# A change to a kernel

A Trainium2 kernel in raw Bass. Each change is traced through the code before it is run; then its result is given, and at the end why.

## The inputs

The reference program's inputs, by name, type and shape:

~~~text
x: float32 [64, 256, 256]
adj: int32 [64, 256, 256]
L0_gnn_W: float32 [256, 256]
L0_gnn_a: float32 [512, 1]
L0_ffn_W_in: float32 [256, 1160]
L0_ffn_conv_w: float32 [640, 4]
L0_ffn_conv_b: float32 [640]
L0_ffn_dt_bias: float32 [8]
L0_ffn_A_log: float32 [8]
L0_ffn_D: float32 [8]
L0_ffn_norm_w: float32 [512]
L0_ffn_W_out: float32 [512, 256]
L0_ffn_W_lin: float32 [256, 256]
L0_ffn_b_lin: float32 [256]
L1_gnn_adj: float32 [1]
L1_gnn_weight: float32 [4, 256, 256]
L1_gnn_bias: float32 [256]
L1_ffn_gate_w: float32 [256, 8]
L1_ffn_gate_b: float32 [8]
L1_ffn_w1: float32 [8, 256, 1024]
L1_ffn_b1: float32 [8, 1024]
L1_ffn_w2: float32 [8, 1024, 256]
L1_ffn_b2: float32 [8, 256]
~~~

## The kernel

This version passes the check below. Parts that the changes do not touch are left out, as marked.

~~~python
from contextlib import ExitStack
import concourse.bass as bass
from concourse import mybir
ALU = mybir.AluOpType
ACT = mybir.ActivationFunctionType
F32 = mybir.dt.float32
BF16 = mybir.dt.bfloat16
I32 = mybir.dt.int32
F32R = mybir.dt.float32r
AX = mybir.AxisListType
# ... lines 11 to 17 stand in the diff
        return
    eng.wait_ge(sem, n)
class Chain:
# ... lines 21 to 24 left out
    def link(self, eng, ins, b, carrier=None):
        self.n += 1
        assert self.n <= self.per
        ins.then_inc(self.sem, 1)
        eng.wait_ge(self.sem, b * self.per + self.n)
        if carrier:
            carrier(eng)
    def end(self):
        assert self.n == self.per, self.n
def graph_mamba_moe(nc, io, out):
    x_d, xt_d, adj_d, adjt_d = io["x"], io["xT"], io["adj"], io["adjT"]
    NB, N, D = x_d.shape
    T = N // P
    DK = D // P
    DIN = io["L0_ffn_W_out"].shape[0]
    H = io["L0_ffn_D"].shape[0]
    HD = DIN // H
    XB = DIN // P
    CONVC = io["L0_ffn_conv_w"].shape[0]
    TAPS = io["L0_ffn_conv_w"].shape[1]
    NS = (CONVC - DIN) // 2
    CB = CONVC // P
    R = io["L1_gnn_weight"].shape[0]
    E = io["L1_ffn_gate_w"].shape[1]
# ... lines 49 to 52 left out
    SLOTS = E * CAP
# ... lines 54 to 57 left out
    SPARE = TILES * GROUP
# ... lines 59 to 62 left out
    WUP = D // P * FF + FB
    WDN = FB * D + D
    GX = D + E
# ... lines 66 to 73 stand in the diff
        def sb(name, shape, dt=F32):
# ... lines 75 to 94 stand in the diff
        ones_row = sb("ones_row", [P, N])
        mhalf = sb("mhalf", [P, T])
        BEATS = 384
# ... lines 98 to 100 left out
        WS = GX + 2 + E
        w_gc = sb("w_gc", [P, DK, WS])
        w_in = sb("w_in", [P, DK, 2 * DIN + 2 * NS + H])
# ... lines 104 to 108 left out
        a_neg = sb("a_neg", [P, 2])
# ... lines 110 to 121 left out
        base = sb("base", [P, E])
# ... lines 123 to 130 left out
        adj = pair("adj_sb", I32, N)
        adjt = pair("adjt_sb", I32, N)
# ... lines 133 to 144 left out
        xs = sb("xs", [P, XB, N])
        zs = sb("zs", [P, XB, N])
        bT, cT = sb("bT", [NS, N]), sb("cT", [NS, N])
        dt_abs, dt_exp, dt_ln = sb("dt_abs", [P, N]), sb("dt_exp", [P, N]), sb("dt_ln", [P, N])
        dt_pos, dt, dA, cs = sb("dt_pos", [P, N]), sb("dt", [P, N]), sb("dA", [P, N]), sb("cs", [P, N])
# ... lines 150 to 156 stand in the diff
            "p (i k d) -> p i k d", i=2, k=DK)
        y, y2 = sb("y", [P, XB, N]), sb("y2", [P, XB, N])
        y2h, y2s = sb("y2h", [P, 2, N]), sb("y2s", [P, N])
        x2, x2b = pair("x2", F32, GX), pair("x2b", F32, GX)
# ... lines 161 to 167 left out
        row = sb("row", [P, T, ROW])
        lg, lg2, ge, eq, rv = (sb(n_, [P, GT, E]) for n_ in ("lg", "lg2", "ge", "eq", "rv"))
        oh = sb("oh", [P, GT, E])
        ohb = sb("ohb", [P, GT, E], BF16)
        cum, cumo, limo = (sb(n_, [P, GT, E]) for n_ in ("cum", "cumo", "limo"))
        lmax, gsum, grec, gmax, rmax, prb, slot1, lm, kept, tr1, df, kd = (
            sb(n_, [P, GT]) for n_ in
            ("lmax", "gsum", "grec", "gmax", "rmax", "prb", "slot1", "lm", "kept", "tr1", "df", "kd"))
        prk = sb("prk", [P, GT, 2])
        slot = sb("slot", [P, GT], I32)
        tid = sb("tid", [P, GT], I32)
# ... lines 179 to 211 left out
        built, rows_named, built_v, a_exp, a_ready = map(sem, ("built", "rows_named", "built_v", "a_exp", "a_ready"))
# ... lines 213 to 220 left out
        ch1, ch1b, ch2, ch3, ch4, chr_ = (Chain(sem(n_), k_) for n_, k_ in
# ... lines 222 to 231 left out
        g_made, g_ready, x_turned, xdt_ready, expo_made, decay_ready, m_ready, y_made = map(
            sem, ("g_made", "g_ready", "x_turned", "xdt_ready", "expo_made", "decay_ready",
                  "m_ready", "y_made"))
# ... lines 235 to 247 left out
        owner_ready, w_row_ready, rowi_ready, idr_in, idr_ready, ids_turned, ids_ready = map(
            sem, ("owner_ready", "w_row_ready", "rowi_ready", "idr_in", "idr_ready", "ids_turned", "ids_ready"))
# ... lines 250 to 255 stand in the diff
            return a.rearrange("(h o) -> h o", o=1)
        gb = io["L1_ffn_gate_b"].partition_broadcast(P)
# ... lines 258 to 304 left out
        def carry(eng):
            sites[0] += 1
            beat = beats[:, sites[0] % BEATS:sites[0] % BEATS + 1]
            if eng is pool_engine[0]:
                return nc.gpsimd.tensor_tensor(beat, mhalf[:, 0:1], mhalf[:, 0:1], ALU.mult)
            else:
                nc.vector.memset(beat, 0.0)
# ... lines 312 to 350 left out
        def _(sp):
# ... lines 352 to 355 left out
            def step(b1_, b2_, b3_, turn_):
# ... lines 357 to 362 left out
                if b2_ is not None:
                    need(sp, masks_ready, b2_)
                    sp.dma_start(adjt[:], adjt_v[b2_]).then_inc(adjt_in, 16)
                if b3_ is not None:
                    sp.wait_ge(x3_ready, b3_ + 1)
                    sp.dma_start(x3_v[b3_], row[:, :, 0:D]).then_inc(x3_out, 16)
                    sp.wait_ge(rstd_ready[3], b3_ + 1)
                    sp.dma_start(rows_v[b3_][:, :, 0:GX + 2], row[:, :, 0:GX + 2]).then_inc(rows_out, 16)
# ... lines 371 to 376 left out
        def _(pool):
            gp = nc.gpsimd
            pool_engine[0] = pool
            gp.memset(ones_row[:], 1.0)
            gp.memset(mhalf[:], -0.5)
            gp.memset(onesb[:], 1.0)
# ... lines 383 to 397 stand in the diff
            gp.iota(tokf[:], [[P, GT]], base=-GB * N, channel_multiplier=1, allow_small_or_imprecise_dtypes=True)
            gp.iota(tile_no[:], [[1, TILES]], base=0, channel_multiplier=0, allow_small_or_imprecise_dtypes=True)
            gp.iota(part_no[:], [[0, 1]], base=0, channel_multiplier=1, allow_small_or_imprecise_dtypes=True)
            gp.iota(steps[:], [[GROUP, TE]], base=0, channel_multiplier=0, allow_small_or_imprecise_dtypes=True)
            gp.iota(ids_init[:], [[1, (SLOTS + SPARE) // P]], base=NT,
                    channel_multiplier=(SLOTS + SPARE) // P).then_inc(built, 1)
            pool.wait_ge(built, 2)
            pool.dma_start(ids_d[0:SLOTS + SPARE, :].rearrange("(p f) o -> p (f o)", p=P), ids_init[:]).then_inc(ids_set, 16)
            def rsqrt(i, b):
                pool.wait_ge(var_ready[i], b + 1)
                gp.tensor_tensor(rstd[i][:], ve[i][:], mhalf[:], ALU.pow).then_inc(rstd_ready[i], 1)
            def place(g):
                pool.wait_ge(slot_ready, g + 1)
                carry(pool)
                for t in range(GT):
                    gp.indirect_dma_start(
                        ids_d, bass.IndirectOffsetOnAxis(slot[:, t:t + 1], 0), tid[:, t:t + 1], None,
                    ).then_inc(ids_out, 16)
            def edge_masks(first, last):
                for r in range(first, last):
                    ins = gp.tensor_scalar(masks[:, :, r, :], adjt[:], float(r + 1), None, ALU.is_equal)
                return ins
            def step(b1_, b2_, b3_, turn_):
# ... lines 421 to 436 left out
                if b1_ is not None:
# ... lines 438 to 440 left out
                    gp.tensor_scalar(noedge[:], adj[:], 0.0, NEG_BIG, ALU.is_le, ALU.mult).then_inc(noedge_ready, 1)
# ... lines 442 to 463 left out
                if b2_ is not None:
# ... lines 465 to 470 left out
                    gp.tensor_tensor(y2s[:], y2h[:, 0, :], y2h[:, 1, :], ALU.add).then_inc(y2s_ready, 1)
# ... lines 472 to 505 left out
            gp.indirect_dma_start(idr, None, ids_v, bass.IndirectOffsetOnAxis(rowi[:], 0)).then_inc(idr_in, 16)
# ... lines 507 to 517 left out
            for n in range(TILES):
                if n >= 1 and n + 1 < TILES:
                    pool.wait_ge(hid_ready, FB * n)
                    carry(pool)
                    fetch_up(n + 1)
                    pool.wait_ge(sum_ready, n)
                    carry(pool)
# ... lines 525 to 533 left out
        def _(act):
            def copy(dst, src):
                return nc.scalar.activation(dst, src, ACT.Copy)
            def tap(c, b):
                src = bank[6][:, 0:N] if c == XB else bank[3 + c // 2][:, (c % 2) * N:(c % 2 + 1) * N]
                return nc.scalar.activation(conv[:, c, :], src, ACT.Identity, bias=conv_b[:, c:c + 1],
                                            scale=conv_w[:, c, TAPS - 1:TAPS])
            act.dma_start(xT[:], xt_v[0]).then_inc(xt_in, 16)
# ... lines 542 to 547 stand in the diff
                act.wait_ge(h_made, 4 * b + i + 1)
                copy(hT[:, d, 512 * c:512 * (c + 1)], bank[6 + c][:, :]).then_inc(hT_ready, 1)
            def step(b1_, b2_, b3_, turn_):
# ... lines 551 to 554 left out
                if b2_ is not None:
                    if is_first(b2_):
                        act.wait_ge(mix_in, 16 * len(mix_loads))
                        nc.scalar.activation(a_neg[:, 0:1], a_log[:], ACT.Exp).then_inc(a_exp, 1)
                    act.wait_ge(proj_made, 5 * b2_ + 1)
                    need(act, dt_ready, b2_)
                    v = bank[6][:, N:2 * N]
                    nc.scalar.activation(dt_abs[:], v, ACT.Abs, bias=dt_b[:]).then_inc(dt_act, 1)
                    act.wait_ge(dt_act, 3 * b2_ + 1)
                    nc.scalar.activation(dt_exp[:], dt_abs[:], ACT.Exp, scale=-1.0).then_inc(dt_act, 1)
                    need(act, xs_ready, b2_)
# ... lines 566 to 572 left out
                if b3_ is not None:
                    act.wait_ge(xn2_ready, b3_ + 1)
                    need(act, h_made, 4 * b3_)
                    copy(xp[0][:], xn2[:]).then_inc(part_a, 1)
                if b2_ is not None:
                    act.wait_ge(dt_act, 3 * b2_ + 2)
                    nc.scalar.activation(dt_ln[:], dt_exp[:], ACT.Ln, bias=1.0).then_inc(dt_act, 1)
# ... lines 580 to 593 left out
                if b2_ is not None:
                    act.wait_ge(proj_made, 5 * b2_ + 4)
                    need(act, yz_ready, 2 * b2_)
# ... lines 597 to 599 left out
                if b2_ is not None:
                    act.wait_ge(conv_ready, 9 * b2_ + 3)
                    need(act, g_made, b2_)
                    nc.scalar.activation(bT[:], conv[0:NS, XB, :], ACT.Silu)
                    nc.scalar.activation(cT[:], conv[NS:P, XB, :], ACT.Silu).then_inc(bc_ready, 1)
                    act.wait_ge(conv_ready, 9 * b2_ + 9)
                    need(act, yd_ready, 2 * b2_)
                    nc.scalar.activation(xs[:], conv[:, 0:XB, :], ACT.Silu).then_inc(xs_ready, 1)
                    act.wait_ge(proj_made, 5 * b2_ + 5)
                    nc.scalar.activation(zs[:, 2:4, :], bank[2][:, :], ACT.Silu).then_inc(zs_ready, 1)
                if b1_ is not None:
                    act.wait_ge(s2_made, b1_ + 1)
                    need(act, e_ready, b1_)
                    for t in range(T):
                        ins = nc.scalar.activation(z[:, t, :], bank[7][:, 0:N], ACT.Identity, bias=s12[:, t, 0:1])
# ... lines 615 to 644 stand in the diff
                        act.wait_ge(proj_made, 5 * b2_ + 5)
                    copy(xn1T[:], bank[5][:, :]).then_inc(xn1T_ready, 1)
                if b2_ is not None:
                    need(act, y2s_ready, b2_)
# ... lines 649 to 657 left out
            def turn(n):
                for k in range(DK):
                    act.wait_ge(xg_turned, DK * n + k + 1)
                    ins = copy(xgT[:, k, :], bank[6 + k][:, 0:GROUP])
                ins.then_inc(xgT_ready, 1)
            def body(n, q, half, lap):
                act.wait_ge(up_in[q % 2], 16 * (half + 1))
                for f in range(FB):
                    act.wait_ge(up_made, FB * n + f + 1)
                    if f == 0 and not (isinstance(n, int) and n == 0):
                        need(act, down_made, TG * n)
                    nc.scalar.activation(hid(f), bank[f % 4][:, 0:GROUP], ACT.Relu,
                                         bias=b1[q % 2][:, f:f + 1]).then_inc(hid_ready, 1)
                if not (isinstance(n, int) and n == TILES - 1):
                    turn(n + 1)
            turn(0)
            tiles(act, body)
        @block.vector
        def _(dve):
            v = nc.vector
# ... lines 678 to 699 stand in the diff
                ins = v.scalar_tensor_tensor(w_gc[:, k, GX + 2:WS], bank[6][:, 0:E], -1.0 / D, gate_w[:, k, :], ALU.mult,
                                             ALU.add)
            ins.then_inc(gwc_ready, 1)
            dve.wait_ge(w_sum_made, 1)
            for k in range(DK):
                ins = v.scalar_tensor_tensor(w_gc[:, k, 0:D], bank[4][:, 0:D], -1.0 / D, w_gat[:, k, 0:D], ALU.mult,
                                             ALU.add)
# ... lines 707 to 711 left out
            carry(dve)
            for i in range(2):
                for k in range(DK):
                    v.tensor_tensor_reduce(junk[:, i, k, :], w_gc[:, k, 0:D], a_bc[:, i, :], 1.0, 0.0, ALU.mult,
                                           ALU.add, w_gc[:, k, GX + i:GX + i + 1])
            dve.wait_ge(gat_more_ready, 1)
            dve.wait_ge(more_sum_made, 1)
            for k in range(DK):
                ins = v.scalar_tensor_tensor(w_gc[:, k, D:GX], bank[4][:, D:GX], -1.0 / D, w_gat[:, k, D:GX], ALU.mult,
                                             ALU.add)
            ins.then_inc(w_gc_ready, 1)
            def deviation(i, src, chain, b):
                for t in range(T):
                    ins = v.bn_stats(stats[i][:, t, :], src[:, t, 0:D])
                chain.link(dve, ins, b, carry)
                for t in range(T):
                    ins = v.bn_aggr(mv[i][:, t, :], stats[i][:, t, :])
                chain.link(dve, ins, b)
                v.tensor_scalar(ve[i][:], mv[i][:, :, 1], EPS, None, ALU.add).then_inc(var_ready[i], 1)
            def normalise(i, dst, src, done, b):
                dve.wait_ge(rstd_ready[i], b + 1)
                for t in range(T):
                    ins = v.tensor_scalar(dst[:, t, :], src[:, t, 0:D], mv[i][:, t, 0:1], rstd[i][:, t:t + 1],
                                          ALU.subtract, ALU.mult)
                ins.then_inc(done, 1)
            def taps(blocks, b):
                first = {XB: 0, 0: 3, 2: 6}[blocks[0]]
                for k in range(1, TAPS):
                    for c in blocks:
                        src = bank[6][:, 0:N] if c == XB else bank[3 + c // 2][:, (c % 2) * N:(c % 2 + 1) * N]
                        ins = v.scalar_tensor_tensor(conv[:, c, k:N], src[:, 0:N - k], conv_w[:, c, TAPS - 1 - k:TAPS - k],
                                                     conv[:, c, k:N], ALU.mult, ALU.add)
                    ins.then_inc(conv_ready, 1)
# ... lines 745 to 753 stand in the diff
                chr_.start()
                dve.wait_ge(lg_in, GB * g + GB)
                lk(v.tensor_reduce(lmax[:], lg[:], AX.X, ALU.max))
                v.tensor_tensor(lg2[:], lg[:], three(lmax), ALU.subtract).then_inc(lg_ready, 1)
                dve.wait_ge(ge_ready, g + 1)
                v.tensor_reduce(gsum[:], ge[:], AX.X, ALU.add)
                lk(v.tensor_reduce(gmax[:], ge[:], AX.X, ALU.max))
                v.reciprocal(grec[:], gsum[:])
                lk(v.tensor_tensor(eq[:], ge[:], three(gmax), ALU.is_equal))
# ... lines 763 to 765 left out
                need(dve, cum_made, g)
                v.tensor_tensor(ohb[:], rev[:], three(rmax), ALU.is_equal).then_inc(oh_ready, 1)
                v.tensor_tensor(oh[:], rev[:], three(rmax), ALU.is_equal)
                need(dve, ids_out, 16 * GT * g)
                lk(v.tensor_scalar(tokf[:], tokf[:], float(GB * N), None, ALU.add))
                v.tensor_copy(tid[:], tokf[:])
                v.tensor_scalar(tr1[:], tokf[:], float(SLOTS + SPARE + 1), None, ALU.add)
            def counts(g):
                lk = lambda ins: chr_.link(dve, ins, g)
# ... lines 775 to 777 left out
                v.tensor_tensor(base[:], base[:], bank[7][:, GT * E:(GT + 1) * E], ALU.add).then_inc(base_ready, 1)
# ... lines 779 to 791 left out
            def remainder(b):
                dve.wait_ge(part_a, b + 1)
                v.tensor_tensor(xp[1][:], xn2[:], xp_hi, ALU.subtract).then_inc(part_v, 1)
            def step(b1_, b2_, b3_, turn_):
# ... lines 796 to 802 left out
                if b2_ is not None:
# ... lines 804 to 806 left out
                    v.tensor_scalar(dt_pos[:], bank[6][:, N:2 * N], dt_b[:], 0.0, ALU.add, ALU.max)
# ... lines 808 to 810 left out
                if b2_ is not None:
# ... lines 812 to 814 left out
                    if is_first(b2_):
                        dve.wait_ge(w_proj_made, 1)
                        for k in range(2):
# ... lines 818 to 831 stand in the diff
                    v.scalar_tensor_tensor(cs3[:], cs_m[:], less_mid[:], cs_r[:], ALU.mult,
                                           ALU.add).then_inc(cs_ready, 1)
                if b1_ is not None:
# ... lines 835 to 837 left out
                    ch1.link(dve, ins, b1_, carry)
                    dve.wait_ge(noedge_ready, b1_ + 1)
                    carry(dve)
                    for t in range(T):
                        ins = v.tensor_tensor_reduce(e[:, t, :], z[:, t, :], noedge[:, t, :], 1.0, -3e38, ALU.add,
                                                     ALU.max, emax[:, t:t + 1])
                    ch1.link(dve, ins, b1_)
# ... lines 845 to 850 left out
                if is_first(b2_):
                    dve.wait_ge(more_made, 1)
                    v.tensor_copy(w_rel[:, :, :, D:GX], bank[6][:, REL:REL + R * DK * E].rearrange(
                        "p (r k e) -> p r k e", r=R, k=DK))
# ... lines 855 to 865 stand in the diff
                if g_ is not None:
                    slots(g_)
                if b2_ is not None:
                    weigh(range(0, 2), b2_)
                if b1_ is not None:
                    dve.wait_ge(prob_ready, 2 * b1_ + 2)
                    ch1.link(dve, v.reciprocal(rsum[:], esum[:]), b1_)
# ... lines 873 to 884 left out
                    for t in range(T):
                        ins = v.scalar_tensor_tensor(x1[:, t, :], bank[t][:, 0:GX], rsum[:, t:t + 1],
                                                     x[:, t, :], ALU.mult, ALU.add)
# ... lines 888 to 894 left out
                if b2_ is not None:
                    for u in range(2):
                        dve.wait_ge(y_made, 2 * b2_ + 1 + u)
                        for j in (2 * u, 2 * u + 1):
                            ins = v.scalar_tensor_tensor(y[:, j, :], xs[:, j, :], d_col[:, j:j + 1],
                                                         bank[2 + u][:, (j % 2) * N:(j % 2 + 1) * N], ALU.mult,
                                                         ALU.add)
# ... lines 902 to 905 left out
                if b3_ is not None:
                    dve.wait_ge(gy_made, b3_ + 1)
# ... lines 908 to 914 stand in the diff
                    best_expert(g_)
                elif b3_ is not None:
                    dve.wait_ge(x3_ready, b3_ + 1)
                    deviation(3, row[:, :, 0:D], ch4, b3_)
                if b2_ is not None:
                    dve.wait_ge(out_made, b2_ + 1)
                    v.tensor_scalar(ve[4][:], bank[5][:, 0:T], 1.0 / DIN, EPS, ALU.mult, ALU.add).then_inc(var_ready[4], 1)
                if g_ is not None and b3_ is not None:
                    dve.wait_ge(x3_ready, b3_ + 1)
                    deviation(3, row[:, :, 0:D], ch4, b3_)
                if b2_ is not None:
# ... lines 926 to 928 left out
                    for t in range(T):
                        ins = v.scalar_tensor_tensor(x2[:, t, :], bank[(4, 2)[t]][:, 0:GX], rstd[4][:, t:t + 1],
                                                     x1b[:, t, :], ALU.mult, ALU.add)
# ... lines 932 to 967 left out
            v.tensor_scalar(w_row[:], owner[:], part_no[:], None, ALU.add).then_inc(w_row_ready, 1)
# ... lines 969 to 982 left out
            def body(n, q, half, lap):
# ... lines 984 to 1004 left out
                v.tensor_tensor(yo[i], yo[i], xg[q][:, :, 0:D], ALU.add).then_inc(yo_ready, 1)
# ... lines 1006 to 1008 left out
        def _(pe):
            mm, turn = nc.tensor.matmul, nc.tensor.transpose
# ... lines 1011 to 1045 left out
            def relate(t, relations):
                for r in relations:
                    for d in range(DK):
                        ins = mm(bank[6 + t][:, 0:GX], hT[:, d, r * N + t * P:r * N + (t + 1) * P],
                                 w_rel[:, r, d, :], start=r == 0 and d == 0, stop=r == R - 1 and d == DK - 1)
                return ins
            def count(g):
                pe.wait_ge(oh_ready, g + 1)
                mm(bank[7][:, 0:E], triub[:], ohb[:, 0, :], start=True, stop=True)
                mm(bank[7][:, E:(GT + 1) * E], onesb[:], ohb[:, 0:1, :].broadcast_to([P, GT, E]), start=True,
                   stop=False, skip_group_check=True)
                mm(bank[7][:, E:GT * E], triub[:], ohb[:, 1:GT, :], start=False, stop=False, skip_group_check=True)
                for j in range(1, GT):
                    ins = mm(bank[7][:, (j + 1) * E:(GT + 1) * E], onesb[:],
                             ohb[:, j:j + 1, :].broadcast_to([P, GT - j, E]), start=False, stop=j == GT - 1,
                             skip_group_check=True)
                ins.then_inc(cum_made, 1)
            def expo(heads, b):
                pe.wait_ge(cs_ready, b + 1)
                for h in heads:
                    if h == 0:
                        pe.wait_ge(zs_ready, 2 * b + 2)
                    elif h == 1:
# ... lines 1069 to 1088 stand in the diff
            def step(b1_, b2_, b3_, turn_):
                if b2_ is not None:
                    if is_first(b2_):
                        pe.wait_ge(mix_in, 16 * len(mix_loads))
                    pe.wait_ge(xn1T_ready, b2_ + 1)
                    need(pe, yd_ready, 2 * b2_)
                    if b3_ is not None:
                        need(pe, x3_ready, b3_)
                    project(bank[6][:, 0:N], DIN + DIN)
                    for k in range(DK):
                        ins = mm(bank[6][:, N:2 * N], w_dt[:, k, :], xn1T[:, k, :], start=k == 0, stop=k == DK - 1)
                    ins.then_inc(proj_made, 1)
                    for u in range(2):
                        if u == 1:
                            need(pe, x2_ready, b2_)
# ... lines 1104 to 1125 left out
                if b3_ is not None:
# ... lines 1127 to 1133 left out
                    for d in range(DK):
                        for c in range(2):
# ... lines 1136 to 1141 left out
                            for part in range(2):
                                if d == 0 and c == 0 and part == 1:
                                    pe.wait_ge(part_v, b3_ + 1)
                                for t in range(T):
                                    ins = mm(bank[6 + c][:, :], xp[part][:, t, d * P:(d + 1) * P],
# ... lines 1147 to 1153 left out
                if b1_ is not None:
# ... lines 1155 to 1157 left out
                    for t in range(T):
                        ins = mm(bank[7][:, t * P:(t + 1) * P], s12[:, t, 1:2].broadcast_to([P, P]), identf[:],
                                 start=True, stop=True)
                    ins.then_inc(s2_made, 1)
                if b3_ is not None:
                    relate(0, range(2, R))
                if b2_ is not None:
# ... lines 1165 to 1180 stand in the diff
                    for c in range(XB):
                        for k in range(DK):
                            mm(bank[6][:, PROJ + c * E:PROJ + (c + 1) * E], w_outT[:, k, c * P:(c + 1) * P],
                               w_lin[:, k, D:GX], start=k == 0, stop=k == DK - 1)
                    pe.wait_ge(rel_in, 16 * len(rel_loads))
                    for r in range(R):
                        for i in range(DK):
                            for k in range(DK):
                                j = REL + (r * DK + i) * E
# ... lines 1190 to 1195 stand in the diff
                    relate(1, range(0, 2))
                if b1_ is not None:
                    pe.wait_ge(wh_ready, b1_ + 1)
                    for t in range(T):
                        pe.wait_ge(prob_ready, 2 * b1_ + t + 1)
                        for k in range(T):
                            ins = turn(bank[0][:, k * N + t * P:k * N + (t + 1) * P], prob[:, t, k * P:(k + 1) * P],
                                       identf[:])
                    ins.then_inc(prob_turned, 1)
                if is_first(b1_):
                    pe.wait_ge(w_out_scaled, 1)
                    for k in range(DK):
                        for c in range(XB):
                            ins = turn(bank[2 + k][:, c * P:(c + 1) * P], w_out[:, c, k * P:(k + 1) * P], identf[:])
                    ins.then_inc(w_out_turned, 1)
                    for i in range(DK):
                        for k in range(DK):
                            mm(bank[6][:, (3 + i) * E:(4 + i) * E], w_linT[:, k, i * P:(i + 1) * P], gwc[:, k, :],
                               start=k == 0, stop=k == DK - 1)
                    for i in range(2):
                        for k in range(DK):
                            ins = mm(bank[6][:, (5 + i) * E:(6 + i) * E], b_cols[:, i, k:k + 1].broadcast_to([P, P]),
# ... lines 1218 to 1224 stand in the diff
                    for t in range(T):
                        for k in range(T):
                            ins = mm(bank[t][:, 0:GX], probT[:, k, t * P:(t + 1) * P], wh[:, k, :],
                                     start=k == 0, stop=k == T - 1)
                    ins.then_inc(hp_made, 1)
                if b2_ is not None:
                    expo(range(4, H), b2_)
                if b3_ is not None:
                    relate(1, range(2, 3))
                if b1_ is not None and not is_last(b1_):
# ... lines 1235 to 1241 stand in the diff
                            for i in range(2):
                                h = 2 * j + i
                                ins = mm(bank[2 + j // 2][HD * i:HD * (i + 1), (j % 2) * N + t * P:(j % 2 + 1) * N],
                                         xdt[:, t, h * HD:(h + 1) * HD], decay[:, h, first:past], start=t == 0,
                                         stop=True, skip_group_check=t == 1)
                        if j % 2:
                            ins.then_inc(y_made, 1)
# ... lines 1249 to 1253 left out
                for t in range(T):
                    if b2_ is not None:
                        for j in range(XB):
                            if t == 0 and j % 2 == 0:
                                pe.wait_ge(yz_ready, 2 * b2_ + 1 + j // 2)
                            ins = mm(bank[(4, 2)[t]][:, 0:GX], y[:, j, t * P:(t + 1) * P], w_proj[:, j, :],
# ... lines 1260 to 1322 left out
def kernel(**inputs):
# ... lines 1324 to 1342 left out
    for name, a in given.items():
        arrays[f"in_{name}"] = a
        io[name] = nc.dram_tensor(f"in_{name}", a.shape, mybir.dt.from_np(a.dtype), kind="ExternalInput").ap()
# ... lines 1346 to 1352 left out
~~~

## The check

Each version is built for the chip and then run in the instruction-level simulator with its race detector on. The run must end, and the outputs must be finite and agree with the reference within bounds. A version can fail by a data race, a semaphore race, a deadlock, NaN or inf, wrong values, a read of memory that it has not written, or a refusal by the build. The simulator fills memory that was never written with NaN and refuses most reads of bytes that still belong to an earlier tile.

## Change 1, to the kernel above

~~~diff
--- before.py
+++ after.py
@@ -11,7 +11,7 @@
 P = 128
 EPS = 1e-5
 NEG_BIG = -9000000000000000.0
-NEG_MASK = -1e30
+TINY, MASKED = 2.0 ** -120, -2.0 ** 60
 SLOPE = 0.2
 def need(eng, sem, n):
     if isinstance(n, int) and n <= 0:
@@ -66,8 +66,9 @@
     ROW = GX + 4
     assert T == 2 and DK == 2 and XB == 4 and CB == XB + 1 and H == 2 * XB and 2 * NS == P
     assert R == 4 and E == 8 and CAP % GROUP == 0 and NT % GROUP == 0 and D % P == 0 and TILES <= P and NB % GB == 0 and NB >= 3 * GB
-    EXPO = (2, 5, 3, 4)
+    EXPO = (2, 3, 4, 5)
     TRI = N + P
+    GW = TRI + T * H
     ctx = ExitStack()
     with ctx:
         ctx.enter_context(nc.allow_non_contiguous_dma(reason="a few small vectors, one value to a partition"))
@@ -75,20 +76,22 @@
             return ctx.enter_context(nc.sbuf_tensor(name, shape, dt))
         def sem(name):
             return ctx.enter_context(nc.semaphore(name))
-        bank = [ctx.enter_context(nc.psum_tensor(f"bank{i}", [P, 512], F32)) for i in range(6)]
-        bank67 = ctx.enter_context(nc.psum_tensor("bank67", [P, 2, 512], F32))
-        bank += [bank67[:, i, :] for i in range(2)]
+        banks = ctx.enter_context(nc.psum_tensor("bank", [P, 8, 512], F32))
+        bank = [banks[:, i, :] for i in range(8)]
         rows_d = nc.dram_tensor("token_rows", [NT, ROW], F32, kind="Internal").ap()
         ids_d = nc.dram_tensor("slot_ids", [SLOTS + SPARE + NT, 1], I32, kind="Internal").ap()
         identf = sb("identf", [P, P])
-        identb = sb("identb", [P, P], BF16)
         onesb = sb("onesb", [P, P], BF16)
         triub = sb("triub", [P, P], BF16)
-        negmask = sb("negmask", [P, P], BF16)
         sel = sb("sel", [P, H // 4, P], BF16)
         selneg = sb("selneg", [P, H // 4, N], BF16)
         row_no = sb("row_no", [P, 1], I32)
-        row_head, row_quad, row_part = (sb(n_, [P, 1], I32) for n_ in ("row_head", "row_quad", "row_part"))
+        row_head, row_quad, row_part, row_mark = (sb(n_, [P, 1], I32) for n_ in
+                                                  ("row_head", "row_quad", "row_part", "row_mark"))
+        mark, named, used, minus_used, spare = (sb(n_, [P, 1]) for n_ in ("mark", "named", "used", "minus_used", "spare"))
+        raise_by, mask_by, first_mark, low, again = (sb(n_, [P, 1]) for n_ in
+                                                     ("raise_by", "mask_by", "first_mark", "low", "again"))
+        factors = sb("factors", [P, N])
         head_off = sb("head_off", [P, 1])
         mine, mine_neg = sb("mine", [P, H // 4]), sb("mine_neg", [P, H // 4])
         less_hi, less_mid = sb("less_hi", [P, 1]), sb("less_mid", [P, 1])
@@ -150,7 +153,8 @@
         cs3 = sb("cs3", [P, N], BF16)
         cs_h, cs_r, cs_m = sb("cs_h", [P, N], BF16), sb("cs_r", [P, N]), sb("cs_m", [P, N], BF16)
         xdt = pair("xdt", F32, DIN)
-        g = sb("g", [P, TRI + T * H])
+        place_no, marked = dt_abs[:], dt_exp[:, 0:P]
+        g, causal = sb("g", [P, GW]), sb("causal", [P, GW])
         dtT = g[:, TRI:TRI + T * H].rearrange("p (t h) -> p t h", t=T)
         decay = sb("decay", [P, H, TRI])
         junk = decay[:, :, :].rearrange("p h n -> p (h n)")[:, 0:2 * DK * D].rearrange(
@@ -250,6 +254,7 @@
         xgn_ready, xg_turned, xgT_ready, up_made, hid_ready, down_made, sum_ready, yo_ready = map(
             sem, ("xgn_ready", "xg_turned", "xgT_ready", "up_made", "hid_ready", "down_made", "sum_ready", "yo_ready"))
         che, chp = Chain(sem("dve_expert"), 5), Chain(sem("dve_plan"), 10)
+        expo_banks = banks[:, 2:4, :], banks[:, 4:6, :]
         def by_tile(a):
             return a.rearrange("(t p) d -> p t d", p=P)
         def col(a):
@@ -383,15 +388,16 @@
             gp.memset(prk[:], 0.0)
             for a, v in ((cpos, 1e4), (cneg, -1e4), (czero, 0.0)):
                 gp.memset(a[:], v)
-            gp.memset(negmask[:], 0.0)
-            gp.memset(identb[:], 0.0)
+            gp.memset(causal[:], 1.0)
             gp.memset(identf[:], 0.0).then_inc(built, 1)
             pool.wait_ge(built, 1)
-            for a in (identf, identb):
-                gp.affine_select(a[:], a[:], [[-1, P]], ALU.not_equal, 1.0, base=0, channel_multiplier=1)
+            gp.affine_select(identf[:], identf[:], [[-1, P]], ALU.not_equal, 1.0, base=0, channel_multiplier=1)
             gp.affine_select(triub[:], onesb[:], [[1, P]], ALU.is_ge, 0.0, base=0, channel_multiplier=-1)
-            gp.affine_select(negmask[:], negmask[:], [[1, P]], ALU.is_ge, NEG_MASK, base=0, channel_multiplier=-1)
+            for first in (0, N):
+                gp.affine_select(causal[:, first:first + P], causal[:, first:first + P], [[1, P]], ALU.is_ge, 0.0, base=0,
+                                 channel_multiplier=-1)
             gp.iota(row_no[:], [[0, 1]], base=0, channel_multiplier=1)
+            gp.iota(place_no, [[0, T], [1, P]], base=0, channel_multiplier=0, allow_small_or_imprecise_dtypes=True)
             gp.iota(base[:], [[CAP, E]], base=0, channel_multiplier=0, allow_small_or_imprecise_dtypes=True)
             gp.iota(lim[:], [[0, GT], [CAP, E]], base=CAP, channel_multiplier=0, allow_small_or_imprecise_dtypes=True)
             gp.iota(rev[:], [[0, GT], [-1, E]], base=E, channel_multiplier=0, allow_small_or_imprecise_dtypes=True)
@@ -542,6 +548,12 @@
             def gate_exponents(g):
                 act.wait_ge(lg_ready, g + 1)
                 nc.scalar.activation(ge[:], lg2[:], ACT.Exp).then_inc(ge_ready, 1)
+            def exponentials(j, b):
+                act.wait_ge(expo_made, 8 * b + 2 * j + 2)
+                if j == 0:
+                    need(act, y_made, 2 * b)
+                nc.scalar.activation(decay[:, 2 * j:2 * j + 2, :], expo_banks[j % 2][:, :, 0:TRI],
+                                     ACT.Exp).then_inc(decay_ready, 1)
             def h_part(i, b):
                 d, c = i // 2, i % 2
                 need(act, gy_made, b)
@@ -615,30 +627,26 @@
                     ins.then_inc(z_ready, 1)
                     need(act, hp_made, b1_)
                     need(act, x1_ready, b1_)
-                    for t in range(T):
-                        copy(x[:, t, D:GX], bank[t][:, GX + 2:WS])
+                    copy(x[:, :, D:GX], banks[:, 0:T, GX + 2:WS])
+                    for t in range(T):
                         ins = nc.scalar.activation(wh[:, t, :], bank[t][:, 0:GX], ACT.Copy, scale=rstd[0][:, t:t + 1])
                     ins.then_inc(wh_ready, 1)
                 nc.scalar.preload_act_table(ACT.Exp)
-                if b2_ is not None:
-                    act.wait_ge(g_made, b2_ + 1)
-                    need(act, m_ready, 4 * b2_)
-                    copy(g[:], bank[5][:, 0:TRI + T * H]).then_inc(g_ready, 1)
                 if b1_ is not None:
                     act.wait_ge(e_ready, b1_ + 1)
                     need(act, prob_turned, b1_)
                     for t in range(T):
                         nc.scalar.activation(prob[:, t, :], e[:, t, :], ACT.Exp, bias=nmax[:, t:t + 1],
                                              accum_out=esum[:, t:t + 1]).then_inc(prob_ready, 1)
+                if b2_ is not None:
+                    exponentials(0, b2_)
+                if b1_ is not None:
                     act.wait_ge(prob_turned, b1_ + 1)
                     need(act, hp_made, b1_)
                     copy(probT[:], bank[0][:, :]).then_inc(probT_ready, 1)
                 if b2_ is not None:
-                    for h in range(H):
-                        act.wait_ge(expo_made, 8 * b2_ + h + 1)
-                        if h == 0:
-                            need(act, y_made, 2 * b2_)
-                        nc.scalar.activation(decay[:, h, :], bank[EXPO[h % 4]][:, 0:TRI], ACT.Exp).then_inc(decay_ready, 1)
+                    for j in range(1, H // 2):
+                        exponentials(j, b2_)
                 if b1_ is not None:
                     act.wait_ge(xn1_turned, b1_ + 1)
                     if b2_ is not None:
@@ -678,22 +686,48 @@
             dve.wait_ge(built, 2)
             v.tensor_scalar(row_head[:], row_no[:], H - 1, None, ALU.bitwise_and)
             v.tensor_scalar(row_quad[:], row_no[:], 5, None, ALU.logical_shift_right)
+            v.tensor_scalar(row_mark[:], row_no[:], 31, 2, ALU.bitwise_and, ALU.logical_shift_left)
             v.tensor_scalar(row_part[:], row_no[:], 3, 3, ALU.logical_shift_right,
                             ALU.bitwise_and).then_inc(rows_named, 1)
             dve.wait_ge(rows_named, 1)
-            v.tensor_tensor(head_off[:], row_head[:], row_quad[:], ALU.subtract)
-            v.tensor_scalar(less_hi[:], row_part[:], 1.0, -1.0, ALU.is_ge, ALU.mult)
-            v.tensor_scalar(less_mid[:], row_part[:], 2.0, -1.0, ALU.is_ge, ALU.mult).then_inc(rows_named, 1)
+            v.tensor_copy(mark[:], row_mark[:])
+            v.tensor_scalar(named[:], row_part[:], 3.0, None, ALU.is_lt)
+            v.tensor_tensor(head_off[:], row_head[:], row_quad[:], ALU.subtract).then_inc(rows_named, 1)
             dve.wait_ge(rows_named, 2)
+            carry(dve)
             for u in range(H // 4):
-                v.tensor_scalar(mine[:, u:u + 1], head_off[:], 4.0 * u, None, ALU.is_equal)
-                ins = v.tensor_scalar(mine_neg[:, u:u + 1], head_off[:], 4.0 * u, -1.0, ALU.is_equal, ALU.mult)
+                ins = v.tensor_scalar(mine[:, u:u + 1], head_off[:], 4.0 * u, named[:], ALU.is_equal, ALU.mult)
             ins.then_inc(rows_named, 1)
             dve.wait_ge(rows_named, 3)
+            v.tensor_scalar(mine_neg[:], mine[:], -1.0, None, ALU.mult)
+            v.tensor_tensor(used[:], mine[:, 0:1], mine[:, 1:2], ALU.add).then_inc(rows_named, 1)
+            dve.wait_ge(rows_named, 4)
+            v.tensor_scalar(minus_used[:], used[:], -1.0, None, ALU.mult)
+            v.tensor_scalar(spare[:], used[:], -1.0, 1.0, ALU.mult, ALU.add).then_inc(rows_named, 1)
+            dve.wait_ge(rows_named, 5)
+            carry(dve)
+            v.tensor_scalar(less_hi[:], row_part[:], 1.0, minus_used[:], ALU.is_ge, ALU.mult)
+            v.tensor_scalar(less_mid[:], row_part[:], 2.0, minus_used[:], ALU.is_ge, ALU.mult)
+            v.tensor_scalar(first_mark[:], mark[:], 0.0, spare[:], ALU.is_equal, ALU.mult)
+            v.tensor_scalar(raise_by[:], spare[:], 1.0 / TINY, None, ALU.mult)
+            v.tensor_scalar(low[:], spare[:], TINY, None, ALU.mult)
+            v.tensor_scalar(mask_by[:], spare[:], MASKED, None, ALU.mult).then_inc(rows_named, 1)
+            dve.wait_ge(rows_named, 6)
+            carry(dve)
+            v.tensor_tensor(again[:], used[:], first_mark[:], ALU.add)
+            v.tensor_scalar(marked, place_no[:, 0:P], mark[:], mask_by[:], ALU.is_lt, ALU.mult)
+            v.tensor_scalar(factors[:], place_no, mark[:], raise_by[:], ALU.is_equal, ALU.mult).then_inc(rows_named, 1)
+            dve.wait_ge(rows_named, 7)
             carry(dve)
             for u in range(H // 4):
                 v.tensor_scalar(sel[:, u, :], ones_row[:, 0:P], mine[:, u:u + 1], None, ALU.mult)
-                v.tensor_scalar(selneg[:, u, :], ones_row[:], mine_neg[:, u:u + 1], None, ALU.mult)
+                v.tensor_scalar(selneg[:, u, 0:P], marked, mine_neg[:, u:u + 1], None, ALU.add)
+                v.tensor_scalar(selneg[:, u, P:N], ones_row[:, P:N], mine_neg[:, u:u + 1], None, ALU.mult)
+            v.tensor_scalar(factors[:], factors[:], 1.0, None, ALU.max).then_inc(rows_named, 1)
+            dve.wait_ge(rows_named, 8)
+            v.tensor_tensor(factors[:, 0:1], first_mark[:], low[:], ALU.max)
+            v.tensor_scalar(factors[:, P:P + 1], again[:], TINY, None, ALU.max).then_inc(rows_named, 1)
+            dve.wait_ge(rows_named, 9)
             dve.wait_ge(gat_in, 16 * len(gat_loads))
             dve.wait_ge(gate_sum_made, 1)
             for k in range(DK):
@@ -745,9 +779,10 @@
                     dve.wait_ge(conv_ready, 9 * b + first + k)
             def weigh(pairs, b):
                 for j in pairs:
-                    dve.wait_ge(decay_ready, 8 * b + 2 * j + 2)
-                    v.tensor_tensor(decay[:, 2 * j:2 * j + 2, :], decay[:, 2 * j:2 * j + 2, :],
-                                    g[:, 0:TRI].unsqueeze(1).broadcast_to([P, 2, TRI]), ALU.mult).then_inc(m_ready, 1)
+                    dve.wait_ge(decay_ready, 4 * b + j + 1)
+                    v.scalar_tensor_tensor(decay[:, 2 * j:2 * j + 2, :], decay[:, 2 * j:2 * j + 2, :], 1.0,
+                                           g[:, 0:TRI].unsqueeze(1).broadcast_to([P, 2, TRI]), ALU.min,
+                                           ALU.mult).then_inc(m_ready, 1)
             def best_expert(g):
                 lk = lambda ins: chr_.link(dve, ins, g)
                 three = lambda a: a[:].unsqueeze(2).broadcast_to([P, GT, E])
@@ -818,14 +853,14 @@
                             ins = v.tensor_copy(w_proj[:, 2 * k:2 * k + 2, 0:D], bank[6 + k].rearrange("p (c d) -> p c d", d=D))
                         ins.then_inc(w_proj_ready, 1)
                         dve.wait_ge(a_exp, 1)
-                        v.tensor_scalar(a_neg[:, 1:2], a_neg[:, 0:1], -1.0, None, ALU.mult).then_inc(a_ready, 1)
+                        v.tensor_scalar(a_neg[:, 1:2], a_neg[:, 0:1], minus_used[:], None, ALU.mult).then_inc(a_ready, 1)
                         dve.wait_ge(a_ready, 1)
                     dve.wait_ge(dt_act, 3 * b2_ + 3)
                     ins = v.tensor_tensor(dt[:], dt_pos[:], dt_ln[:], ALU.add)
                     ins.then_inc(dt_ready, 1)
                     dve.wait_ge(dt_ready, b2_ + 1)
                     ch2.link(dve, v.tensor_scalar(dA[:], dt[:], a_neg[:, 1:2], None, ALU.mult), b2_)
-                    ch2.link(dve, v.tensor_tensor_scan(cs[:], ones_row[:], dA[:], 0.0, ALU.mult, ALU.add), b2_)
+                    ch2.link(dve, v.tensor_tensor_scan(cs[:], factors[:], dA[:], 1.0, ALU.mult, ALU.add), b2_)
                     ch2.link(dve, v.tensor_copy(cs_h[:], cs[:]), b2_)
                     ch2.link(dve, v.scalar_tensor_tensor(cs_r[:], cs_h[:], less_hi[:], cs[:], ALU.mult, ALU.add), b2_)
                     ch2.link(dve, v.tensor_copy(cs_m[:], cs_r[:]), b2_)
@@ -855,11 +890,13 @@
                     v.tensor_copy(w_proj[:, :, D:GX], bank[6][:, PROJ:PROJ + XB * E].rearrange(
                         "p (c e) -> p c e", c=XB)).then_inc(more_ready, 1)
                 if b2_ is not None:
+                    dve.wait_ge(g_made, b2_ + 1)
+                    v.tensor_tensor(g[:], bank[3][:, 0:GW], causal[:], ALU.mult).then_inc(g_ready, 1)
                     dve.wait_ge(g_ready, b2_ + 1)
                     for t in range(T):
                         dve.wait_ge(x_turned, 2 * b2_ + t + 1)
                         ins = v.tensor_tensor(xdt[:, t, :].rearrange("p (h c) -> p h c", h=H),
-                                              bank[3 + t][:, :].rearrange("p (h c) -> p h c", h=H),
+                                              bank[4 + t][:, :].rearrange("p (h c) -> p h c", h=H),
                                               dtT[:, t, :].unsqueeze(2).broadcast_to([P, H, HD]), ALU.mult)
                         ins.then_inc(xdt_ready, 1)
                 g_ = to_slot(turn_)
@@ -908,7 +945,7 @@
                     dve.wait_ge(x2b_ready, b3_ + 1)
                     need(dve, x3_out, 16 * b3_)
                     need(dve, rows_out, 16 * b3_)
-                    ins = v.tensor_tensor(row[:, :, 0:GX], bank67[:, :, 0:GX], x2b[:], ALU.add)
+                    ins = v.tensor_tensor(row[:, :, 0:GX], banks[:, 6:8, 0:GX], x2b[:], ALU.add)
                     ins.then_inc(x3_ready, 1)
                 g_ = to_route(turn_)
                 if g_ is not None:
@@ -1069,20 +1106,20 @@
                         pe.wait_ge(g_ready, b + 1)
                     elif h in (2, 3):
                         pe.wait_ge(xdt_ready, 2 * b + h - 1)
-                    else:
-                        pe.wait_ge(decay_ready, 8 * b + h - 3)
-                    mm(bank[EXPO[h % 4]][:, :].rearrange("p (s l) -> p s l", s=T)[:, :, 0:P], identb[:],
-                       negmask[:].unsqueeze(1).broadcast_to([P, T, P]), start=True, stop=True)
+                    elif h % 2 == 0:
+                        pe.wait_ge(decay_ready, 4 * b + h // 2 - 1)
+                    q, u = h % 4, h // 4
+                    mm(bank[EXPO[q]][:, 0:N], sel[32 * q:32 * q + 32, u, :], cs3[32 * q:32 * q + 32, :],
+                       start=True, stop=False, skip_group_check=True)
+                for h in heads:
+                    q, u = h % 4, h // 4
+                    mm(bank[EXPO[q]][:, N:TRI], sel[32 * q:32 * q + 32, u, :], cs3[32 * q:32 * q + 32, P:N],
+                       start=True, stop=False, skip_group_check=True)
                 for first, width, s, l in ((0, N, 0, 0), (N, TRI - N, P, P)):
                     for h in heads:
                         q, u = h % 4, h // 4
-                        mm(bank[EXPO[q]][:, first:first + width], sel[32 * q:32 * q + 3 * H, u, :],
-                           cs3[32 * q:32 * q + 3 * H, l:N], start=False, stop=False, skip_group_check=True)
-                for first, width, s, l in ((0, N, 0, 0), (N, TRI - N, P, P)):
-                    for h in heads:
-                        q, u = h % 4, h // 4
-                        ins = mm(bank[EXPO[q]][:, first:first + width], cs3[32 * q:32 * q + 3 * H, s:s + P],
-                                 selneg[32 * q:32 * q + 3 * H, u, 0:width], start=False, stop=True,
+                        ins = mm(bank[EXPO[q]][:, first:first + width], cs3[32 * q:32 * q + 32, s:s + P],
+                                 selneg[32 * q:32 * q + 32, u, 0:width], start=False, stop=True,
                                  skip_group_check=True)
                         if s:
                             ins.then_inc(expo_made, 1)
@@ -1165,16 +1202,16 @@
                     pe.wait_ge(dt_ready, b2_ + 1)
                     pe.wait_ge(zs_ready, 2 * b2_ + 1)
                     pe.wait_ge(bc_ready, b2_ + 1)
-                    mm(bank[5][:, 0:N], bT[:, 0:P], cT[:], start=True, stop=True)
-                    mm(bank[5][:, N:TRI], bT[:, P:N], cT[:, P:N], start=True, stop=True)
-                    for t in range(T):
-                        ins = turn(bank[5][:, TRI + t * H:TRI + (t + 1) * H], dt[0:H, t * P:(t + 1) * P],
+                    mm(bank[3][:, 0:N], bT[:, 0:P], cT[:], start=True, stop=True)
+                    mm(bank[3][:, N:TRI], bT[:, P:N], cT[:, P:N], start=True, stop=True)
+                    for t in range(T):
+                        ins = turn(bank[3][:, TRI + t * H:TRI + (t + 1) * H], dt[0:H, t * P:(t + 1) * P],
                                    identf[0:H, 0:H])
                     ins.then_inc(g_made, 1)
                     pe.wait_ge(xs_ready, b2_ + 1)
                     for t in range(T):
                         for c in range(XB):
-                            ins = turn(bank[3 + t][:, c * P:(c + 1) * P], xs[:, c, t * P:(t + 1) * P], identf[:])
+                            ins = turn(bank[4 + t][:, c * P:(c + 1) * P], xs[:, c, t * P:(t + 1) * P], identf[:])
                         ins.then_inc(x_turned, 1)
                 if is_first(b2_):
                     pe.wait_ge(lin_more_ready, 1)
@@ -1190,6 +1227,8 @@
                                 ins = mm(bank[6][:, j:j + E], w_relT[:, r, k, i * P:(i + 1) * P], gwc[:, k, :],
                                          start=k == 0, stop=k == DK - 1)
                     ins.then_inc(more_made, 1)
+                if b2_ is not None:
+                    expo(range(0, 2), b2_)
                 if b3_ is not None:
                     if b1_ is not None:
                         pe.wait_ge(z_ready, b1_ + 1)
@@ -1218,7 +1257,7 @@
                                      gwc[:, k, :], start=k == 0, stop=k == DK - 1)
                     ins.then_inc(lin_more_made, 1)
                 if b2_ is not None:
-                    expo(range(0, 4), b2_)
+                    expo(range(2, 4), b2_)
                 if b1_ is not None:
                     pe.wait_ge(probT_ready, b1_ + 1)
                     pe.wait_ge(wh_ready, b1_ + 1)
@@ -1235,7 +1274,7 @@
                     attend(0, b1_ + 1)
                     attend(1, b1_ + 1).then_inc(wh_made, 1)
                 if b2_ is not None:
-                    pe.wait_ge(decay_ready, 8 * b2_ + 8)
+                    pe.wait_ge(decay_ready, 4 * b2_ + 4)
                     for j in range(XB):
                         pe.wait_ge(m_ready, 4 * b2_ + j + 1)
                         for t, first, past in ((0, 0, N), (1, N, TRI)):
~~~

### Trace

1. The hunks in order.
 - Constants: `NEG_MASK` goes; `TINY, MASKED` arrive.
 - `EXPO` becomes (2,3,4,5); `GW` = TRI + T*H.
 - The PSUM tensors become one `banks` [P,8,512]; `identb` and `negmask` go; small [P,1] columns and `factors` [P,N] arrive.
 - `place_no` and `marked` alias `dt_abs` and `dt_exp`; `causal` [P,GW] arrives.
 - `expo_banks` pairs banks 2-3 and 4-5.
 - Pool builds `causal` and `place_no`.
 - Act gets `exponentials`, two heads an instruction; Act's `copy(g...)` goes.
 - DVE builds step rows under `rows_named` 1 to 9.
 - `weigh` waits on `decay_ready` in fours and clips at 1.0.
 - `a_neg` and the scan take the new columns.
 - DVE makes `g` from bank 3; x turns move to banks 4 and 5.
 - `row` reads `banks[:, 6:8]`.
 - `expo` loses the mask matmul, uses 32 rows and starts two regions; it is called for 0-1, 2-3 and 4-7.
 - `y` waits for `decay_ready` 4b+4.

2. Pool setup. `causal` is memset before `identf`'s increment, and `pool.wait_ge(built, 1)` precedes the selects. Columns 0:128 and 256:384 become l>=s triangles; the rest stays 1. DVE reads `place_no` after `dve.wait_ge(built, 2)`, whose second increment is on a later Pool iota; each core takes its instructions in turn. Closed by that wait.

3. DVE columns. For p=33: head 1, quad 1, part 0, so `mine[:,0]`=1, `used`=1, `spare`=0. For p=32: head_off=-1, so spare, mark 0, `first_mark`=1. For p=34: mark 8, spare. For p=24: part 3, `named`=0, hence spare. Each stage that reads a previous column follows a `rows_named` wait, 1 through 9, one increment each; the count agrees. `marked` and `place_no` have been read by waits 7 and 8, before DVE can start the normalisation that leads to Act's `dt_abs`.

4. The scan. Does a spare row become a step? Row p=34: `factors[0]`=2^-120, `factors[8]`=2^120, `factors[128]`=2^-120, `factors[136]`=2^120, others 1. From initial 1.0 with dA=0 it gives TINY, then 1 from place 8, TINY at 128, 1 from 136. A used row has `factors[0]`=max(0,0)=0, so it starts at dA, and `factors[128]`=max(1,TINY)=1. Correct. `a_neg` times `minus_used` gives zero in spare rows, and `less_hi`, `less_mid` are zero there, so `cs3` keeps the step.

5. The mask. `selneg` holds -2^60 where place < mark. The product with `cs3[s]` is -2^60 when l < mark <= s, and about -2^-60 when both lie below the mark. Used rows leave marks out, so the largest uncovered gap is 8 places; there s>l leaves a positive exponent. `ALU.min` with 1.0 and the zero of `causal` remove it. Even an exp overflow would be clipped before the product, though its intermediate inf depends on unseen inputs.

6. Semaphores of `expo`. h=0 waits `zs_ready` 2b+2 (bank 2), h=1 `g_ready` (bank 3), h=2 and 3 `xdt_ready` 2b+1 and 2b+2 (banks 4, 5). h=4 waits `decay_ready` 4b+1 (pair 2-3 read), h=6 waits 4b+2 (pair 4-5 read). Act's j=0 waits `expo_made` 8b+2, made by the first call; j=1 waits 8b+4, made by `range(2, 4)`; j=3 waits 8b+8. These counts agree.
 Cycle? PE's first call needs DVE's `g_ready`, whose own wait is for `g_made`, issued earlier. Act's `probT` copy comes after j=0, and PE's `prob` turns come before expo 2-3. DVE's `weigh(range(0, 2))` follows `xdt`. No printed cycle.

7. `g` moves from bank 5 to bank 3. PE waits `dt_ready`, `zs_ready` 2b+1 and `bc_ready`. Bank 3 carried conv blocks 0 and 1, and `bc_ready` implies only `conv_ready` 9b+3, the block XB. Could PE write bank 3 while DVE's `taps` for blocks 0-1 still read it? `dt_ready` is a DVE increment; if all `taps` calls stand before the `dt` add, it orders them. Those calls are in left-out lines, so this stays undecided.

8. `g` itself: Act's `need(act, m_ready, 4 * b2_)` went with Act's copy. Now DVE writes and reads `g` itself, and its wait for `y_made` 2b+2, which PE raises only after waiting for `m_ready` 4b+4, covers the earlier reads. One PSUM input with one SBUF input is legal. Turns into banks 4 and 5 follow `xs_ready` and the `zs_ready` wait.

9. The `expo` accumulation, heads 0 and 1 in banks 2 and 3.
 First loop: `mm(bank[EXPO[q]][:, 0:N], sel..., cs3..., start=True, stop=False, ...)` puts cs[l] in columns 0:256 and sets their bits.
 Second loop: `mm(bank[EXPO[q]][:, N:TRI], ..., start=True, stop=False, ...)` puts cs[l] in 256:384 of the same bank, on the same 128 partitions.
 Third: `mm(bank[EXPO[q]][:, first:first + width], cs3..., selneg..., start=False, stop=True, ...)` for both regions.
 Does the second `start=True` spare the first region's bits? The Trainium skill (PSUM) says a `first_mm` matmul clears the bits over the whole 2 KiB bank on the quadrants written, and that a second open group's clear makes the first group's next matmul overwrite its partial sum, with no error raised. So bits of 0:256 are clear when the third arrives, and it overwrites.

10. Does the removed code corroborate that reach? Its start matmul named columns 0:128 and 256:384 only, and the next matmul put 0:256 with `start=False`. For heads 4 to 7, columns 128:256 carried bits from the expos of heads 0 to 3, so they came right only because the start cleared beyond the columns written. This supports the bank-wide rule, although clearing only the spanned range would also explain it; the documented rule is the bank.

11. Effect by numbers. In 0:256 the exponent becomes -cs[s] plus the mask, instead of cs[l]-cs[s]. As cs is negative and falling, -cs[s] >= 0, exp >= 1, and `ALU.min` makes it 1. So for sources s<128 the decay is 1 for every l up to 255. Region 256:384 was the last started, so its bits stand and it is right. Every head and every batch goes through this path, so half of each scan loses its decay. Values stay finite; `skip_group_check=True` keeps a group check from objecting.

12. Remaining places. `copy(x[:, :, D:GX], banks[:, 0:T, GX + 2:WS])` has shapes [P,2,E] on both sides. `exponentials` reads [P,2,TRI] over two banks into the like slice of `decay`. The `y` matmuls into banks 2 and 3 follow `decay_ready` 4b+4. Operands of 32 rows start at 32q, which is legal. Added SBUF is a few KiB a partition.

13. Weighing: the cleared bits of step 9 are certain on every schedule and silent, while the bank 3 ordering of step 7 rests on unseen lines. The forecast is finite but wrong outputs, from the lost cs[l] term in columns 0:256.

Verdict before the run: it gives wrong values (chance of passing: 7 in 100).

### Result

The version produced NaN or inf.

~~~text
NonfiniteError: dt.float32@bank_set+1024:[[4096, 128], [512, 2], [1, 384]]_acted has 11584 nonfinite elements, 11.783854166666668%
~~~

## Trying a fix

Step 9 found it. Offset +1024 is bank 2, and 2 by 384 is the pair bank 2 and 3 read by `exponentials`: lost cs[l] leaves exp(-cs[s]), which overflows in 11584 elements before the `ALU.min` of step 11. The second region must join the first start's clear.

~~~diff
--- before.py
+++ after.py
@@ -1115,5 +1115,5 @@
                     q, u = h % 4, h // 4
                     mm(bank[EXPO[q]][:, N:TRI], sel[32 * q:32 * q + 32, u, :], cs3[32 * q:32 * q + 32, P:N],
-                       start=True, stop=False, skip_group_check=True)
+                       start=False, stop=False, skip_group_check=True)
                 for first, width, s, l in ((0, N, 0, 0), (N, TRI - N, P, P)):
                     for h in heads:
~~~

The start on columns 0:256 clears the whole bank on all four quadrants, so the matmul on 256:384 without a start overwrites there and leaves the first region's bits set. Both `selneg` matmuls then add, giving cs[l]-cs[s]. No count or space changes. Remaining risks are overflow in the gap of up to 8 unmasked places and the bank 3 ordering that step 7 left undecided; neither is shown by the message, so a pass is likely. Chance of passing: 85 in 100.

The patched version passed the check.

The run confirms that the one flag clears the nonfinite values and that the outputs then agree within bounds, with no race reported; the patched version was not run on a chip. The patch cures the fault and gives up nothing: the paired exponentials, the step masks and the split `expo` calls all stay. No other printed place needs the same mend. The passing run does not show by which lines the bank 3 order of step 7 is held.

## Why change 1 failed

The rule that decides the case is that of the Trainium skill's page on PSUM: a first matmul clears the written bits, not the data, over the whole bank on the quadrants it writes. Before the change, `expo` had one start matmul for each head. It named columns 0:128 and 256:384 in a single instruction, and the head's other matmuls in `expo` had `start=False`.

By the same rule a chip would lose cs[l] too. There `min` would likely turn inf into 1, giving wrong numbers (not run on a chip).

The trace in hindsight. Step 9 reached the cause, and the repair changes exactly the start flag it blamed. The error is in step 11: "Values stay finite". It had just set the exponent to -cs[s] >= 0 and exp >= 1, but put no bound on it, and it let the later `ALU.min` stand for the Act output.

The check lists NaN or inf as a failure, and `exponentials` writes `decay` before `weigh` clips it. Step 5 had noted that intermediate inf and left it as input-dependent. The new masks at every few places show that the design keeps positive exponents to short gaps. A sum over up to 128 places escapes that bound. The inputs are not printed, so inf was likely rather than provable.

Step 11 is also loose in giving decay 1 "for every l up to 255": places under a mark get the exp of a hugely negative number, 0, which the causal zero hides. Step 13 carries step 11's error on: it calls the fault silent and forecasts finite outputs, so the verdict named wrong values where the run stopped on nonfinite ones.

The bank 3 order left undecided in step 7 is the same in the patched version, whose simulator run raised nothing.

To carry over. When a change splits one PSUM bank into column regions whose accumulations are open at once in the same quadrants, allow no start there after the first matmul; then follow the damaged value through each intermediate instruction, since exp can overflow before a later clip.
